# A change to a kernel

A Trainium2 kernel in raw Bass. Each change is traced through the code before it is run; then its result is given, and at the end why.

## The inputs

From the reference program:

~~~python
kernel_name = 'mk_lm_tower_d2_tok_ids768_r4_3ac4ac'
~~~

The reference program's inputs, by name, type and shape:

~~~text
x: int32 [128, 128]
L0_tok_emb: float32 [8000, 192]
L0_tok_norm_w: float32 [2, 192]
L0_tok_in_proj_w: float32 [2, 192, 768]
L0_tok_conv_w: float32 [2, 384, 1, 4]
L0_tok_conv_b: float32 [2, 384]
L0_tok_x_proj_w: float32 [2, 384, 44]
L0_tok_dt_proj_w: float32 [2, 12, 384]
L0_tok_dt_proj_b: float32 [2, 384]
L0_tok_A_log: float32 [2, 384, 16]
L0_tok_D: float32 [2, 384]
L0_tok_out_proj_w: float32 [2, 384, 192]
L0_attn_W_in: float32 [192, 768]
L0_attn_conv_w: float32 [384, 1, 4]
L0_attn_conv_b: float32 [384]
L0_attn_W_x: float32 [384, 44]
L0_attn_W_dt: float32 [12, 384]
L0_attn_b_dt: float32 [384]
L0_attn_A_log: float32 [384, 16]
L0_attn_D: float32 [384]
L0_attn_W_out: float32 [384, 192]
L0_ffn_Wqk: float32 [192, 384]
L0_ffn_bqk: float32 [384]
L0_ffn_Wv: float32 [3, 192, 64]
L0_ffn_bv: float32 [3, 64]
L0_ffn_conv_w: float32 [64, 1, 3]
L0_ffn_conv_b: float32 [64]
L0_ffn_glob: float32 [4, 64]
L0_ffn_pos_bias: float32 [64, 64]
L0_ffn_Wg1: float32 [192, 32]
L0_ffn_bg1: float32 [32]
L0_ffn_Wg2: float32 [32, 3]
L0_ffn_bg2: float32 [3]
L0_ffn_Wp: float32 [192, 192]
L0_ffn_bp: float32 [192]
L1_attn_Wq: float32 [192, 192]
L1_attn_bq: float32 [192]
L1_attn_Wk: float32 [192, 192]
L1_attn_bk: float32 [192]
L1_attn_Wv: float32 [192, 192]
L1_attn_bv: float32 [192]
L1_attn_Wo: float32 [192, 192]
L1_attn_bo: float32 [192]
L1_ffn_in_weight: float32 [768, 192]
L1_ffn_in_bias: float32 [768]
L1_ffn_out_weight: float32 [768, 192]
~~~

## The kernel

This version passes the check below. Parts that the changes do not touch are left out, as marked.

~~~python
from contextlib import ExitStack
import concourse.bass as bass
from concourse import mybir
F32, BF16 = mybir.dt.float32, mybir.dt.bfloat16
U32 = mybir.dt.uint32
ALU, ACT, AX = mybir.AluOpType, mybir.ActivationFunctionType, mybir.AxisListType
P = 128
# ... lines 8 to 33 stand in the diff
QK, QK_COPY = (11, 12, 13, 14), (12, 13, 14, 15)
EV, EV_BIAS, QC = (15, 16), (16, 17), 18
# ... lines 36 to 44 left out
def upto(i, per, k):
    value = i * per + k
    return max(value, 0) if isinstance(value, int) else value
class Silent:
    def wait_ge(self, *_):
        return self
    def matmul(self, *_, **__):
        return self
    def transpose(self, *_, **__):
        return self
    def then_inc(self, *_):
        return self
def tower(nc, A, out, scratch):
    B, T = 128, 128
    V_, C = A["emb"].shape
    SEQS = 4
    S = 2
    ROUNDS = B // (SEQS * S)
    N = SEQS * T
    KC, CH = 96, C // 96
    DI = A["out_w"].shape[1]
    MB = DI // P
    L = 3
    NS = A["A_log"].shape[2]
# ... lines 69 to 77 stand in the diff
    HID_ = A["ffn_wi"].shape[1]
# ... lines 79 to 86 stand in the diff
    with ExitStack() as ctx:
        def sb(name, shape, dt=F32):
            return ctx.enter_context(nc.sbuf_tensor(name, shape, dt))
        def sem(name):
            return ctx.enter_context(nc.semaphore(name))
        in_w = sb("in_w", [KC, L, CH, 2 * DI])
        norm_w = sb("norm_w", [KC, 2, CH])
        conv_w = sb("conv_w", [P, L, MB, 4])
        conv_b = sb("conv_b", [P, L, MB])
        x_w = sb("x_w", [P, L, MB, XD])
# ... lines 97 to 102 stand in the diff
        gate1_w = sb("gate1_w", [KC, CH, 32])
        gate1_b = sb("gate1_b", [32, 1])
# ... lines 105 to 119 left out
        v_b = sb("v_b", [P, H, DH + 1])
# ... lines 121 to 125 left out
        ident = sb("ident", [P, P])
        identb = sb("identb", [P, P], BF16)
        causal = sb("causal", [P, SEQS, P], BF16)
# ... lines 129 to 147 stand in the diff
        fetched = sb("fetched", [P, SEQS, C])
# ... lines 149 to 164 left out
        g1 = qk[0:32, 5, :]
# ... lines 166 to 187 stand in the diff
        dve_link, act_link, pool_link = map(sem, ("dve_link", "act_link", "pool_link"))
        weights = [
            (in_w[:, 0:2], A["in_w"].rearrange("l (k p) n -> p l k n", p=KC)),
# ... lines 191 to 228 left out
        for to, name in ((q_w, "Wq"), (k_w, "Wk")):
# ... lines 230 to 232 left out
        for to, name in ((q_b, "bq"), (k_b, "bk")):
# ... lines 234 to 242 left out
        ctx.enter_context(nc.allow_non_contiguous_dma(reason="small vectors, loaded once"))
        def scans(part):
            return part != "last"
        def scanned_before(part, k):
            return not (part == "first" and k <= 0)
        def posts(part, k):
            return scanned_before(part, k) and (part != "last" or k == 0)
        def group_of(k):
            return k // SLOTS, k % SLOTS % S, k % SLOTS // S
        def tail_at(part, k, beat):
# ... lines 253 to 256 left out
            return (-1, 0, k * BEATS + BEATS - TAIL0 + beat) if k < 2 else (-1, 1, (k - 2) * BEATS + beat)
# ... lines 258 to 265 stand in the diff
            per = fills["loop"]
            start = {"first": 0, "loop": fills["first"] - per, "last": fills["first"] - per}[part]
# ... lines 268 to 273 left out
        def bank_of(part, i, key):
            n = fill_no(part, i, key)
            return n % SIDE, upto(0 if part == "first" else i, fills["loop"] // SIDE, n // SIDE + 1)
        def last_in_banks(part, i, keys, own=None):
            latest = {}
            for n in [fill_no(part, i, key) for key in keys] + ([] if own is None else [fill_no(part, i, own) - SIDE]):
                if part != "first" or n >= 0:
                    latest[n % SIDE] = max(latest.get(n % SIDE, n), n)
            return [(x, upto(0 if part == "first" else i, fills["loop"] // SIDE, n // SIDE + 1)) for x, n in sorted(latest.items())]
        parts = (("first", -1, SLOTS), ("loop", 0, SLOTS), ("last", 0, 5))
        def tensor_program(pe, part, i, numbering=False):
            place = places[part]
            count = [0]
            def fill(name, after=()):
                if numbering:
                    place[name] = fills[part]
                    fills[part] += 1
                    return bank[0], full[0]
                for x, value in last_in_banks(part, i, after, name):
                    pe.wait_ge(free[x], value)
                x, _ = bank_of(part, i, name)
                return bank[x], full[x]
            def turn(name, src, after=()):
# ... lines 297 to 300 left out
                ins.then_inc(filled, 1)
            def from_xT(name, src, weight, m, after=()):
                tile, filled = fill(name, after)
                for k in range(CH):
                    ins = pe.matmul(tile[0:m, :], weight(k), src[:, k, :], start=k == 0, stop=k == CH - 1)
                ins.then_inc(filled, 1)
            def to_tokens(name, src, weight, p, cols=C, after=()):
                tile, filled = fill(name, after)
                for b in range(2 * p, 2 * p + 2):
                    to = tile[:, (b % 2) * cols:(b % 2 + 1) * cols]
# ... lines 311 to 349 stand in the diff
                    p = OUT.index(beat)
                    pe.wait_ge(y_free, upto(i, SLOTS * MB, k * MB))
                    tile, filled = fill((0, k, "out", p))
# ... lines 353 to 356 left out
                    ins.then_inc(filled, 1)
            def before(k, beat):
# ... lines 359 to 368 left out
                if beat == XPROJ:
                    pe.wait_ge(u_ready, upto(i, SLOTS, k + 1))
                    tile, filled = fill(name + ("x",))
# ... lines 372 to 396 stand in the diff
                    pe.wait_ge(t_xn, upto(i, 2 * 3, t * 3 + x + 1))
                    turn(name + ("xT", x, k), mixed)
            def turned(name, x):
                return [name + ("xT", x, k) for k in range(CH)]
            def attend(name, beat, count, at_score, at_pt, at_av, scores, width, t0):
# ... lines 402 to 405 left out
                if a is not None:
                    tile, filled = fill(name + ("pT", t0 + a), [name + ("score", t0 + a)])
# ... lines 408 to 473 left out
            def mlp(name, beat, t):
# ... lines 475 to 478 left out
                if beat in FFN:
                    p = FFN.index(beat)
                    pe.wait_ge(hid_ready, upto(i, 2, t + 1))
                    tile, filled = fill(name + ("ffn", p))
# ... lines 483 to 486 left out
                    ins.then_inc(filled, 1)
            for name_, first, last in parts:
                if name_ != part:
# ... lines 490 to 497 stand in the diff
                            before(k, beat)
# ... lines 499 to 507 left out
        for part in places:
# ... lines 509 to 515 left out
        def _(pe):
            pe.wait_ge(set_up, 1)
# ... lines 518 to 522 left out
            tensor_program(pe, "last", ROUNDS)
        def sync_program(sp, part, i):
            def wait_free(*keys):
# ... lines 526 to 558 stand in the diff
                            wait_free((r, s, "ffn", 0), (r, s, "ffn", 1))
                            sp.dma_start(out.rearrange("(g b) t c -> g t b c", b=SEQS)[i * S + (r * S + s)], ht[s][:, :, :]).then_inc(stored, 16)
        @block.sync
        def _(sp):
            sp.sem_inc(stored, 16)
            sp.dma_start(ids, A["ids"]).then_inc(ids_loaded, 16)
            for to, src in weights:
                sp.dma_start(to, src).then_inc(loaded, 16)
            sp.wait_ge(consts_dve, 1)
            for to, src in padded:
                sp.dma_start(to, src).then_inc(loaded, 16)
            sync_program(sp, "first", 0)
            with sp.Fori(1, ROUNDS) as i:
# ... lines 572 to 580 stand in the diff
                links[0] += 1
                ins.then_inc(pool_link, 1)
                pool.wait_ge(pool_link, links[0] if part == "first" else
                             upto(i, POOL_LINKS[1], POOL_LINKS[0] - POOL_LINKS[1] + links[0]))
            def next_rows(g):
                pool.sem_inc(gate_pool, 1)
# ... lines 587 to 589 left out
                pool.sem_inc(gate_pool, 1)
                for b in range(SEQS):
# ... lines 592 to 615 stand in the diff
                    link(pool.tensor_tensor(step[:, x, :], step[:, x, :], mean_var[:, x, :, 1], ALU.add))
                    pool.sem_inc(gate_pool, 1)
                    return pool.tensor_scalar(var[:, x, :], step[:, x, :], EPS, None, ALU.add)
                pool.sem_inc(gate_pool, 1)
                return pool.tensor_scalar(var[:, x, :], mean_var[:, x, :, 1], EPS, None, ALU.add)
            def normalise(x, rms, to, src):
                link(pool.tensor_tensor(step[:, x, :], var[:, x, :], rstd[:, x, :], ALU.mult))
                link(pool.tensor_tensor(step[:, x, :], step[:, x, :], rstd[:, x, :], ALU.mult))
                pool.sem_inc(gate_pool, 1)
# ... lines 625 to 634 left out
            def before(k, beat):
                k += 1
                r, s, l = group_of(k)
                if beat == NORM_VAR:
                    pool.wait_ge(stat_ready, upto(i, SLOTS, k + 1))
# ... lines 640 to 646 stand in the diff
                    pool.wait_ge(h_moved, upto(i, SLOTS, k - 1))
                    pool.sem_inc(gate_pool, 1)
                    pool.tensor_copy(h[s][:, :, :], fetched[:, :, :]).then_inc(h_copied, 1)
                    pool.wait_ge(h_copied, upto(i, 2, g + 1))
                    next_rows(g + 1)
# ... lines 652 to 658 stand in the diff
                    add_eps(1, False).then_inc(t_var, 1)
# ... lines 660 to 662 left out
                if beat == T_BIAS and x < 2:
                    pool.wait_ge(t_xn, upto(i, 2 * 3, t * 3 + x + 1))
                    pool.tensor_tensor(ht[s][:, :, :], ht[s][:, :, :],
                                       (ep_b, o_b)[x][:, :].unsqueeze(1).broadcast_to([P, SEQS, C]), ALU.add).then_inc(t_biased, 1)
            for name_, first, last in parts:
                if name_ != part:
# ... lines 669 to 683 stand in the diff
                            r, s, beat_ = at
# ... lines 685 to 688 left out
        def _(pool):
# ... lines 690 to 718 left out
        def scalar_program(act, part, i):
            links = [0]
            def link(ins):
                links[0] += 1
                ins.then_inc(act_link, 1)
                act.wait_ge(act_link, links[0] if part == "first" else
                            upto(i, ACT_LINKS[1], ACT_LINKS[0] - ACT_LINKS[1] + links[0]))
            def take(name):
                x, value = bank_of(part, i, name)
                act.wait_ge(full[x], value)
                return bank[x], free[x]
            def emptied(*names):
                for x, value in last_in_banks(part, i, names):
                    act.wait_ge(free[x], value)
# ... lines 733 to 754 stand in the diff
            def before(k, beat):
                k += 1
                r, s, l = group_of(k)
# ... lines 758 to 761 left out
                if beat in TURNED:
                    kk = TURNED.index(beat)
                    copy(name + ("xT", kk), xT[:, kk, :], KC)
                if beat in IN_COPY:
# ... lines 766 to 772 stand in the diff
                    else:
                        copy(name + ("in", m), gate[s][:, m - MB, :])
                if beat == SILU:
                    emptied(*[name + ("in", m) for m in range(2 * MB)])
                    act.activation(u[:, :, :], u[:, :, :], ACT.Silu).then_inc(u_ready, 1)
# ... lines 778 to 803 stand in the diff
                    root(1).then_inc(t_rstd, 1)
                if beat in T_TURNED:
                    kk = T_TURNED.index(beat)
                    copy(name + ("xT", x, kk), t_xT[:, kk, :], KC)
            def attend(name, beat, count, at_exps, at_copy, t, t0):
                a = units(beat, at_exps, count)
                if a is not None:
                    tile, freed = take(name + ("score", t0 + a))
                    act.wait_ge(least_ready, upto(i, 2 * TAIL_UNITS, t * TAIL_UNITS + t0 + a + 1))
                    for b in range(SEQS):
                        ins = act.activation(probs[(t0 + a) % 2][:, b, :], tile[:, b * P:(b + 1) * P], ACT.Exp,
                                             bias=least[:, (t0 + a) % UNITS, b:b + 1], scale=-1.0)
# ... lines 816 to 856 left out
            for name_, first, last in parts:
                if name_ != part:
# ... lines 859 to 866 stand in the diff
                            r, s, beat_ = at
# ... lines 868 to 873 left out
        def _(act):
            act.wait_ge(loaded, LOADED)
            act.wait_ge(log_a_capped, 1)
            act.activation(decay[:, :, :, :], decay[:, :, :, :], ACT.Exp).then_inc(log_a, 1)
# ... lines 878 to 884 left out
        def vector_program(dve, part, i):
            links = [0]
            def link(ins):
                links[0] += 1
                ins.then_inc(dve_link, 1)
                dve.wait_ge(dve_link, links[0] if part == "first" else
                            upto(i, DVE_LINKS[1], DVE_LINKS[0] - DVE_LINKS[1] + links[0]))
            def take(name):
                x, value = bank_of(part, i, name)
                dve.wait_ge(full[x], value)
                return bank[x], free[x]
            def emptied(*names):
# ... lines 897 to 912 stand in the diff
            def post(k, beat):
                r, s, l = group_of(k - 1)
                if beat in Y:
# ... lines 916 to 922 stand in the diff
                    if p == 0 and l == 0:
# ... lines 924 to 926 left out
                    tile, freed = take((0, k, "out", p))
                    add_to(ht[s] if l == 2 else h[s], h[s], tile, p).then_inc(freed, 1)
                    if p == 1:
                        emptied((0, k, "out", 0), (0, k, "out", 1))
                        dve.sem_inc(h_moved, 1)
# ... lines 932 to 939 left out
            def before(k, beat):
# ... lines 941 to 950 left out
                if beat in CONV:
                    m = CONV.index(beat)
                    tile, freed = take(name + ("in", m))
                    x = tile[:, :].rearrange("p (b t) -> p b t", t=T)
                    acc = u[:, m, :].rearrange("p (b t) -> p b t", t=T)
                    dve.wait_ge(tap_ready, upto(i, SLOTS * MB, k * MB + m + 1))
                    for lag in range(1, 4):
                        ins = dve.scalar_tensor_tensor(out=acc[:, :, lag:T], in0=x[:, :, 0:T - lag],
                                                       scalar=conv_w[:, l, m, 3 - lag:4 - lag],
                                                       in1=acc[:, :, lag:T], op0=ALU.mult, op1=ALU.add)
                        if lag < 3:
                            link(ins)
# ... lines 963 to 969 stand in the diff
                    dve.tensor_tensor(delta[s][:, m, :], log, delta[s][:, m, :], ALU.add).then_inc(delta_ready, 1)
            def norm(x, beat, s):
                if beat in T_STAT:
                    half = T_STAT.index(beat)
# ... lines 974 to 976 left out
            def values(name, p, bias, cols):
                tile, freed = take(name + (p,))
                dve.tensor_tensor(vv[:, 2 * p:2 * p + 2, 0:cols], tile[:, 0:2 * cols].rearrange("p (b c) -> p b c", b=2),
                                  bias.unsqueeze(1).broadcast_to([P, 2, cols]), ALU.add).then_inc(freed, 1)
# ... lines 981 to 1004 left out
            def top_two(name, beat, t):
# ... lines 1006 to 1022 left out
                if beat == TOP[2]:
                    p0, p1, p2 = (s_[2][:, :, e] for e in range(E))
                    ge, lt, left = s_[4], s_[5], s_[6]
                    for x, (a, b) in enumerate(((p0, p1), (p0, p2), (p1, p2))):
                        dve.tensor_tensor(ge[:, :, x], a, b, ALU.is_ge)
                        ins = dve.tensor_tensor(lt[:, :, x], a, b, ALU.is_lt)
# ... lines 1029 to 1070 left out
            for name_, first, last in parts:
                if name_ != part:
                    continue
                for k in range(first, last):
# ... lines 1075 to 1080 stand in the diff
                            before(k, beat)
                        at = tail_at(part, k, beat)
# ... lines 1083 to 1090 left out
        def _(dve):
            dve.memset(q_w[:, :, :, :], 0.0)
            dve.memset(k_w[:, :, :, :], 0.0)
            dve.memset(q_b[:, :], 0.0)
            dve.memset(k_b[:, :], 0.0)
# ... lines 1096 to 1105 stand in the diff
            dve.tensor_scalar(wrap, idf, 0.0, float(V_), ALU.is_lt, ALU.mult).then_inc(consts_dve, 1)
            dve.wait_ge(consts_dve, 3)
            dve.tensor_tensor(idf, idf, wrap, ALU.add).then_inc(consts_dve, 1)
            dve.wait_ge(consts_dve, 4)
            dve.tensor_scalar(rows[:, 0:B], idf, 0.0, float(V_ - 1), ALU.max, ALU.min).then_inc(rows_ready, 1)
            dve.wait_ge(loaded, LOADED)
            dve.tensor_scalar(decay[:, :, :, :], decay[:, :, :, :], LARGEST_LOG, None, ALU.min).then_inc(log_a_capped, 1)
# ... lines 1113 to 1115 left out
            dve.tensor_scalar(q_b[:, :], q_b[:, :], -(DH ** -0.5), None, ALU.mult)
            dve.tensor_scalar(qk_b[:, 0:1], qk_b[:, 0:1], -(HD ** -0.5), None, ALU.mult)
# ... lines 1118 to 1124 stand in the diff
                loop_links = vector_program(dve, "loop", i)
            vector_program(dve, "last", ROUNDS)
# ... lines 1127 to 1141 left out
def kernel(**inputs):
# ... lines 1143 to 1148 left out
    for name, given in _INS.items():
# ... lines 1150 to 1152 left out
        A[name] = nc.dram_tensor(f"in_{name}_dram", a.shape, _mybir.dt.from_np(a.dtype), kind="ExternalInput").ap()
    out = nc.dram_tensor("out_0_dram", (128, 128, 192), _mybir.dt.float32, kind="ExternalOutput").ap()
    scratch = nc.dram_tensor("bc_dram", (2, 2, 16, 512), _mybir.dt.float32, kind="Internal").ap()
# ... lines 1156 to 1158 left out
~~~

## The check

Each version is built for the chip and then run in the instruction-level simulator with its race detector on. The run must end, and the outputs must be finite and agree with the reference within bounds. A version can fail by a data race, a semaphore race, a deadlock, NaN or inf, wrong values, a read of memory that it has not written, or a refusal by the build. The simulator fills memory that was never written with NaN and refuses most reads of bytes that still belong to an earlier tile. The race detector takes semaphore waits and drains, with what follows from them, as order. Queue order serves between TensorE's matmuls and transposes, except in the row-tile case below; on another engine it does not order a compute instruction's write after an earlier compute instruction's read, whatever the distance. It also counts as data races, when nothing orders them, two engines on one PSUM bank and 32-partition quadrant, reads included; two matmuls from different row tiles of one tiling mode into one bank and quadrant; and two Pool instructions in which different Q7 cores both read or both write the same 16 partitions, the cores being counted from each operand's start partition. A wait on an engine's compute instruction covers its earlier compute instructions. Most reads of SBUF or PSUM bytes last written under another tensor's name are refused, padding included.

## Change 1, to the kernel above

~~~diff
--- before.py
+++ after.py
@@ -8,26 +8,27 @@
 EPS = 1e-5
 MASKED = 3.0e38
 LARGEST_LOG = 80.0
+LEAST_RATE, ENDLESS = 1.0e-30, 200.0
 EXP_SET = "natural_log_exp_and_others"
 DVE_LINKS = (120, 160)
 ACT_LINKS = (29, 30)
 POOL_LINKS = (42, 56)
 BEATS = 48
-Y = (0, 1, 3)
-OUT = (5, 6)
-RES = (6, 7)
-STAT = (7, 8)
-NORM_VAR, NORM_ROOT, NORM_X = 9, 10, 11
-TURN, TURNED = (12, 13), (13, 14)
-IN, IN_COPY, CONV = (14, 16, 18, 15, 17, 19), (15, 17, 19, 16, 18, 20), (16, 18, 20)
-SILU = 21
-NEXT_ROWS = 13
-XPROJ, XCOPY, BT, BTCOPY = 23, 24, 24, 25
-STORE = 25
-DT, DT_COPY, DT_EXP = (25, 27, 29), (26, 28, 30), (27, 29, 31)
-SOFT, WEIGHT, WT, WTCOPY = (29, 31, 33), (30, 32, 34), (32, 34, 36), (33, 35, 37)
-DIAG0, CLOAD0 = 41, 43
-TAIL0 = 11
+LEAD, LAG = 3, 4
+Y = (2, 3, 4)
+OUT = (6, 7)
+RES = (7, 8)
+STAT = (8, 9)
+NORM_VAR, NORM_ROOT, NORM_X = 10, 11, 12
+TURN, TURNED = (13, 14), (14, 15)
+IN, IN_COPY, CONV = (15, 17, 19, 16, 18, 20), (16, 18, 20, 17, 19, 21), (17, 19, 21)
+SILU = 22
+NEXT_ROWS = 14
+XPROJ, XCOPY = 24, 25
+STORE = 26
+DT, DT_COPY, DT_EXP = (26, 28, 30), (27, 29, 31), (28, 30, 32)
+SOFT, WEIGHT = (30, 32, 34), (31, 33, 35)
+TAIL0 = 12
 T_STAT, T_VAR, T_ROOT, T_X, T_BIAS, T_TURN, T_TURNED = (0, 1), 2, 3, 4, 5, (5, 6), (6, 7)
 EX, HE, ML = 0, 41, 106
 GATE, GATE_COPY, GATE2, TOP, TOP_EXP = 8, 9, 10, (11, 13, 15), (12, 14)
@@ -69,9 +70,7 @@
     R = A["dt_w"].shape[1]
     XD = R + 2 * NS
     SLOTS = S * L
-    PAIRS = NS // 2
-    CHUNKS = PAIRS * MB
-    assert 2 * CHUNKS == BEATS
+    assert NS * MB == BEATS
     E, HD = 3, 64
     H, DH, HG = 12, 16, 4
     HGS = H // HG
@@ -79,8 +78,8 @@
     FB = HID_ // P
     UNITS = 4
     GATHER = 16 * SEQS
-    DAS, HRS, CRS, DGS = 2, 3, 2, 2
-    INS, SIDE = 3, 2
+    HRS, ROWS = 4, 3
+    SIDE = 2
     TAIL_UNITS = E + H
     places = {"first": {}, "loop": {}, "last": {}}
     fills = {"first": 0, "loop": 0, "last": 0}
@@ -97,6 +96,7 @@
         dt_w = sb("dt_w", [R, L, DI])
         dt_b = sb("dt_b", [P, L, MB])
         decay = sb("decay", [P, L, MB, NS])
+        endless = sb("endless", [P, L * MB])
         skip = sb("skip", [P, L * MB])
         skips = sb("skips", [P, L * MB, P])
         out_w = sb("out_w", [P, L, MB, C])
@@ -129,19 +129,17 @@
         ones = sb("ones", [1, P])
         rows = sb("rows", [P, B + 2 * SEQS], U32)
         rows_now = sb("rows_now", [P, SEQS], U32)
-        dA = [sb(f"dA{x}", [P, SEQS, 2, T]) for x in range(DAS)]
-        dg = [sb(f"dg{x}", [P, SEQS, 2, T]) for x in range(DGS)]
-        state = [sb(f"state{x}", [P, SEQS, 2, T]) for x in range(HRS)]
-        cw = [sb(f"cw{x}", [P, SEQS, 2, T]) for x in range(CRS)]
+        state = [sb(f"state{x}", [P, MB, N]) for x in range(HRS)]
+        bw = [sb(f"bw{x}", [P, N]) for x in range(ROWS)]
+        cw = [sb(f"cw{x}", [P, N]) for x in range(ROWS)]
         delta = [sb(f"delta{s}", [P, MB, N]) for s in range(S)]
         gate = [sb(f"gate{s}", [P, MB, N]) for s in range(S)]
-        wT = [sb(f"wT{s}", [P, MB, N]) for s in range(S)]
+        w = [sb(f"w{s}", [P, MB, N]) for s in range(S)]
         u = sb("u", [P, MB, N])
-        w = sb("w", [P, MB, N])
-        bT = [sb(f"bT{s}", [P, PAIRS, SEQS, 2]) for s in range(S)]
+        spare = sb("spare", [P, MB, N])
         x_dbl = sb("x_dbl", [XD, N])
-        xT = w[:, :, :].rearrange("p m n -> p (m n)")[0:KC, 0:CH * N].rearrange("p (k n) -> p k n", n=N)
-        xn = [wT[s][:, :, :].rearrange("p m n -> p (m n)")[:, 0:SEQS * C].rearrange("p (b c) -> p b c", c=C)
+        xT = spare[:, :, :].rearrange("p m n -> p (m n)")[0:KC, 0:CH * N].rearrange("p (k n) -> p k n", n=N)
+        xn = [w[s][:, :, :].rearrange("p m n -> p (m n)")[:, 0:SEQS * C].rearrange("p (b c) -> p b c", c=C)
               for s in range(S)]
         h = [sb(f"h{s}", [P, SEQS, C]) for s in range(S)]
         ht = [sb(f"ht{s}", [P, SEQS, C]) for s in range(S)]
@@ -166,22 +164,23 @@
         hid = qk
         ids = probs[0][:, 0, :].bitcast(mybir.dt.int32)
         idf, wrap = probs[0][:, 1, :], probs[0][:, 2, :]
-        ins_ = [ctx.enter_context(nc.psum_tensor(f"in{x}", [P, 512], F32)) for x in range(INS)]
+        dA = [ctx.enter_context(nc.psum_tensor(f"dA{m}", [P, 512], F32)) for m in range(MB)]
         y_sum = [ctx.enter_context(nc.psum_tensor(f"y_sum{d}", [P, 512], F32)) for d in range(MB)]
         bank = [ctx.enter_context(nc.psum_tensor(f"side{x}", [P, 512], F32)) for x in range(SIDE)]
         loaded, ids_loaded, gathered, stored, bc_stored = map(sem, ("loaded", "ids_loaded", "gathered", "stored", "bc_stored"))
-        cw_loaded = [sem(f"cw_loaded{x}") for x in range(CRS)]
+        bw_loaded = [sem(f"bw_loaded{x}") for x in range(ROWS)]
+        cw_loaded = [sem(f"cw_loaded{x}") for x in range(ROWS)]
         consts, consts_dve, log_a_capped, log_a, set_up, diag_set, rows_ready, rows_picked = map(
             sem, ("consts", "consts_dve", "log_a_capped", "log_a", "set_up", "diag_set", "rows_ready", "rows_picked"))
         gate_pool, gate_dve, gate_sp = map(sem, ("gate_pool", "gate_dve", "gate_sp"))
         full = [sem(f"full{x}") for x in range(SIDE)]
         free = [sem(f"free{x}") for x in range(SIDE)]
-        exp_ready, in_ready, scanned, weighed, summed, diag_ready = map(
-            sem, ("exp_ready", "in_ready", "scanned", "weighed", "summed", "diag_ready"))
+        exp_ready, in_ready, scanned, first_weighed, weighed, summed = map(
+            sem, ("exp_ready", "in_ready", "scanned", "first_weighed", "weighed", "summed"))
         y_free, h_moved, h_copied = map(sem, ("y_free", "h_moved", "h_copied"))
         stat_ready, var_ready, rstd_ready, xn_ready = map(sem, ("stat_ready", "var_ready", "rstd_ready", "xn_ready"))
-        tap_ready, u_ready, gate_ready, soft_ready, delta_ready, w_ready = map(
-            sem, ("tap_ready", "u_ready", "gate_ready", "soft_ready", "delta_ready", "w_ready"))
+        tap_ready, u_ready, gate_ready, soft_ready, delta_ready, w_ready, delta_set = map(
+            sem, ("tap_ready", "u_ready", "gate_ready", "soft_ready", "delta_ready", "w_ready", "delta_set"))
         t_stat, t_var, t_rstd, t_xn, t_biased = map(sem, ("t_stat", "t_var", "t_rstd", "t_xn", "t_biased"))
         top_in, top_out, qc_ready, least_ready, hid_ready = map(
             sem, ("top_in", "top_out", "qc_ready", "least_ready", "hid_ready"))
@@ -258,8 +257,8 @@
         def units(beat, at, count):
             x, off = divmod(beat - at, UNIT)
             return x if off == 0 and 0 <= x < count else None
-        def ahead(beat):
-            return [x for x in ((0, 1, 2) if beat == 0 else (beat + 2,)) if x < BEATS]
+        def ahead(k, beat, lead):
+            return (k, beat + lead) if beat + lead < BEATS else (k + 1, beat + lead - BEATS)
         def behind(k, beat, lag):
             return (k, beat - lag) if beat >= lag else (k - 1, beat - lag + BEATS)
         def fill_no(part, i, key):
@@ -311,39 +310,21 @@
                     for k in range(CH):
                         ins = pe.matmul(to, src[:, k, b * T:(b + 1) * T], weight(k), start=k == 0, stop=k == CH - 1)
                 ins.then_inc(filled, 1)
-            def scan_inputs(k, beat):
-                _, s, l = group_of(k)
-                for x in ahead(beat):
-                    c, half = divmod(x, 2)
-                    pair, d = divmod(c, MB)
-                    if half == 0 and pair == 0 and not numbering:
-                        for x_, value in last_in_banks(part, i, [(k // SLOTS, k % SLOTS, "wT", d)]):
-                            pe.wait_ge(free[x_], value)
-                    if half == 0 and d == 0:
-                        pe.wait_ge(diag_ready, upto(i, SLOTS * PAIRS, k * PAIRS + pair + 1))
-                    pe.wait_ge(scanned, upto(i, SLOTS * BEATS, k * BEATS + x + 1 - INS))
-                    to = ins_[(k * BEATS + x) % INS]
-                    for b in (2 * half, 2 * half + 1):
-                        ins = pe.matmul(to[:, b % 2 * 256:(b % 2 + 1) * 256], wT[s][:, d, b * T:(b + 1) * T],
-                                        dg[(k * PAIRS + pair) % DGS][:, b, :, :].rearrange("p j t -> p (j t)"),
-                                        start=True, stop=True)
-                    ins.then_inc(in_ready, 1)
             def scan_sums(k, beat):
-                k, x = behind(k, beat, 3)
+                k, x = behind(k, beat, LAG)
                 if k < (0 if part == "first" else -1) or (part == "last" and k >= 0):
                     return
                 _, s, l = group_of(k)
-                c, j = divmod(x, 2)
-                pair, d = divmod(c, MB)
-                if j == 0:
-                    pe.wait_ge(weighed, upto(i, SLOTS * CHUNKS, k * CHUNKS + c + 1))
-                    if pair == 0:
-                        pe.wait_ge(y_free, upto(i, SLOTS * MB, (k - 1) * MB + d + 1))
-                        pe.matmul(y_sum[d][:, :], skips[:, l * MB + d, :], u[:, d, :], start=True, stop=False)
-                ins = pe.matmul(y_sum[d][:, :].rearrange("p (b t) -> p b t", t=T), ident[:, :],
-                                state[(k * CHUNKS + c) % HRS][:, :, j, :], start=False, stop=pair == PAIRS - 1 and j == 1)
-                if j == 1:
-                    ins.then_inc(summed, 1)
+                n, m = divmod(x, MB)
+                if n == 0:
+                    pe.wait_ge(y_free, upto(i, SLOTS * MB, (k - 1) * MB + m + 1))
+                    pe.matmul(y_sum[m][:, :], skips[:, l * MB + m, :], u[:, m, :], start=True, stop=False)
+                if m == 0:
+                    pe.wait_ge(first_weighed, upto(i, SLOTS * NS, k * NS + n + 1))
+                else:
+                    pe.wait_ge(weighed, upto(i, SLOTS * NS * 2, (k * NS + n) * 2 + m))
+                pe.matmul(y_sum[m][:, :], ident[:, :], state[n % HRS][:, m, :], start=False, stop=n == NS - 1
+                          ).then_inc(summed, 1)
             def post(k, beat):
                 _, s, l = group_of(k - 1)
                 if beat in OUT:
@@ -372,25 +353,11 @@
                     for m in range(MB):
                         ins = pe.matmul(tile[0:XD, :], x_w[:, l, m, :], u[:, m, :], start=m == 0, stop=m == MB - 1)
                     ins.then_inc(filled, 1)
-                if beat == BT:
-                    tile, filled = fill(name + ("bT",))
-                    for b in range(SEQS):
-                        for m in range(MB):
-                            ins = pe.matmul(tile[:, b * NS:(b + 1) * NS], u[:, m, b * T:(b + 1) * T],
-                                            x_w[:, l, m, R:R + NS], start=m == 0, stop=m == MB - 1)
-                    ins.then_inc(filled, 1)
                 if beat in DT:
                     m = DT.index(beat)
                     tile, filled = fill(name + ("dt", m), [name + ("x",)])
                     pe.matmul(tile[:, :], dt_w[:, l, m * P:(m + 1) * P], x_dbl[0:R, :], start=True, stop=True
                               ).then_inc(filled, 1)
-                if beat in WT:
-                    m = WT.index(beat)
-                    pe.wait_ge(w_ready, upto(i, SLOTS * MB, k * MB + m + 1))
-                    tile, filled = fill(name + ("wT", m))
-                    for b in range(SEQS):
-                        ins = pe.transpose(tile[:, b * T:(b + 1) * T], w[:, m, b * T:(b + 1) * T], ident[:, :])
-                    ins.then_inc(filled, 1)
             def norm_turned(name, x, beat, t):
                 if beat in T_TURN:
                     k = T_TURN.index(beat)
@@ -490,8 +457,6 @@
                     continue
                 for k in range(first, last):
                     for beat in range(BEATS):
-                        if k >= 0 and scans(part):
-                            scan_inputs(k, beat)
                         if posts(part, k):
                             post(k, beat)
                         if part != "last":
@@ -526,33 +491,36 @@
                 for x, value in last_in_banks(part, i, keys):
                     sp.wait_ge(free[x], value)
                     sp.sem_inc(gate_sp, 1)
-            def load_weights(k, pair):
+            def load_inputs(k, n):
                 _, s, _ = group_of(k)
-                piece = k * PAIRS + pair
-                if pair == 0:
-                    sp.wait_ge(bc_stored, upto(i, 32 * SLOTS, 32 * (k + 1)))
+                if n == 0:
+                    sp.wait_ge(bc_stored, upto(i, 16 * SLOTS, 16 * (k + 1)))
                     sp.sem_inc(gate_sp, 1)
-                sp.wait_ge(weighed, upto(i, SLOTS * CHUNKS, (piece + 1 - CRS) * MB))
+                row = k * NS + n
+                sp.wait_ge(in_ready, upto(i, SLOTS * BEATS, (row + 1 - ROWS) * MB))
                 sp.sem_inc(gate_sp, 1)
-                sp.dma_start(cw[piece % CRS][:, :, :, :].rearrange("p b j t -> p (b j t)"),
-                             scratch[s:s + 1, 1].rearrange("o n t -> o (n t)")[:, pair * 1024:(pair + 1) * 1024].broadcast_to([P, 1024])
-                             ).then_inc(cw_loaded[piece % CRS], 16)
+                sp.dma_start(bw[row % ROWS][:, :], scratch[s:s + 1, 0, n, :].broadcast_to([P, N])).then_inc(bw_loaded[row % ROWS], 16)
+            def load_outputs(k, n):
+                _, s, _ = group_of(k)
+                row = k * NS + n
+                sp.wait_ge(first_weighed, upto(i, SLOTS * NS, row + 1 - ROWS))
+                sp.sem_inc(gate_sp, 1)
+                sp.wait_ge(weighed, upto(i, SLOTS * NS * 2, (row + 1 - ROWS) * 2))
+                sp.sem_inc(gate_sp, 1)
+                sp.dma_start(cw[row % ROWS][:, :], scratch[s:s + 1, 1, n, :].broadcast_to([P, N])).then_inc(cw_loaded[row % ROWS], 16)
             for name_, first, last in parts:
                 if name_ != part:
                     continue
                 for k in range(first, last):
                     for beat in range(BEATS):
-                        if k >= 0 and scans(part) and beat % 6 == 1 and beat // 6 + 1 < PAIRS:
-                            load_weights(k, beat // 6 + 1)
+                        for load, early in ((load_inputs, LEAD + 5), (load_outputs, 3)):
+                            k_, x = ahead(k, beat, early)
+                            if part != "last" and k_ >= 0 and x % MB == 0:
+                                load(k_, x // MB)
                         if part != "last" and beat == STORE:
                             r, s, _ = group_of(k + 1)
                             wait_free((r, (k + 1) % SLOTS, "x"))
-                            for j in range(2):
-                                sp.dma_start(scratch[s, 1].rearrange("n t -> (n t)").rearrange("(q b j t) -> j q b t", b=SEQS, j=2, t=T)[j],
-                                             x_dbl[R + NS + j:XD:2, :].rearrange("q (b t) -> q b t", t=T)
-                                             ).then_inc(bc_stored, 16)
-                        if part != "last" and beat == CLOAD0:
-                            load_weights(k + 1, 0)
+                            sp.dma_start(scratch[s].rearrange("a n t -> (a n) t"), x_dbl[R:XD, :]).then_inc(bc_stored, 16)
                         at = tail_at(part, k, beat)
                         if at is not None and at[2] - ML == OUTPUT:
                             r, s, _ = at
@@ -572,9 +540,10 @@
                 sync_program(sp, "loop", i)
             sync_program(sp, "last", ROUNDS)
             sp.wait_ge(stored, 16 * S * ROUNDS + 16)
-            sp.wait_ge(bc_stored, 32 * (SLOTS * ROUNDS + 1))
-            sp.wait_ge(cw_loaded[0], 16 * (SLOTS * ROUNDS * PAIRS // CRS + 1))
-            sp.wait_ge(cw_loaded[1], 16 * (SLOTS * ROUNDS * PAIRS // CRS))
+            sp.wait_ge(bc_stored, 16 * (SLOTS * ROUNDS + 1))
+            for x in range(ROWS):
+                sp.wait_ge(bw_loaded[x], 16 * len(range(x, SLOTS * ROUNDS * NS + 3, ROWS)))
+                sp.wait_ge(cw_loaded[x], 16 * len(range(x, SLOTS * ROUNDS * NS + 1, ROWS)))
         def pool_program(pool, part, i):
             links = [0]
             def link(ins):
@@ -592,24 +561,24 @@
                     pool.indirect_dma_start(out=fetched[:, b, :], out_offset=None, in_=A["emb"][:, :],
                                             in_offset=bass.IndirectOffsetOnAxis(ap=rows_now[:, b:b + 1], axis=0)
                                             ).then_inc(gathered, 16)
-            def weigh(k, c):
-                pair, d = divmod(c, MB)
-                pool.wait_ge(scanned, upto(i, SLOTS * BEATS, k * BEATS + 2 * c + 2))
-                if d == 0:
-                    pool.wait_ge(cw_loaded[pair % CRS], upto(i, 16 * SLOTS * PAIRS // CRS, 16 * ((k * PAIRS + pair) // CRS + 1)))
-                pool.tensor_tensor(state[c % HRS][:, :, :, :], state[c % HRS][:, :, :, :], cw[pair % CRS][:, :, :, :],
-                                   ALU.mult).then_inc(weighed, 1)
-            def diagonals(k, pair):
+            def make_input(k, x):
                 _, s, _ = group_of(k)
-                if pair == 0:
-                    x, value = bank_of(part, i, (k // SLOTS, k % SLOTS, "bT"))
-                    pool.wait_ge(free[x], value)
-                pool.wait_ge(in_ready, upto(i, SLOTS * BEATS, 2 * MB * (k * PAIRS + pair + 1 - DGS)))
-                pool.sem_inc(gate_pool, 1)
-                pool.affine_select(out=dg[pair % DGS][:, :, :, :].rearrange("p b j t -> p (b j) t"),
-                                   in_=bT[s][:, pair, :, :].rearrange("p b j -> p (b j)").unsqueeze(2).broadcast_to([P, SEQS * 2, T]),
-                                   compare_op=ALU.is_equal, fill=0.0, base=0, pattern=[[0, SEQS * 2], [-1, T]],
-                                   channel_multiplier=1).then_inc(diag_ready, 1)
+                n, m = divmod(x, MB)
+                row = k * NS + n
+                if n == 0:
+                    pool.wait_ge(w_ready, upto(i, SLOTS * MB, k * MB + m + 1))
+                if m == 0:
+                    pool.wait_ge(bw_loaded[row % ROWS], upto(i, 16 * SLOTS * NS // ROWS, 16 * (row // ROWS + 1)))
+                pool.wait_ge(summed, upto(i, SLOTS * BEATS, k * BEATS + x + 1 - HRS * MB))
+                pool.tensor_tensor(state[n % HRS][:, m, :], w[s][:, m, :], bw[row % ROWS][:, :], ALU.mult).then_inc(in_ready, 1)
+            def weigh(k, x):
+                n, m = divmod(x, MB)
+                row = k * NS + n
+                if m == 1:
+                    pool.wait_ge(cw_loaded[row % ROWS], upto(i, 16 * SLOTS * NS // ROWS, 16 * (row // ROWS + 1)))
+                pool.wait_ge(scanned, upto(i, SLOTS * BEATS, k * BEATS + x + 1))
+                pool.tensor_tensor(state[n % HRS][:, m, :], state[n % HRS][:, m, :], cw[row % ROWS][:, :], ALU.mult
+                                   ).then_inc(weighed, 1)
             def add_eps(x, rms):
                 if rms:
                     link(pool.tensor_tensor(step[:, x, :], mean_var[:, x, :, 0], mean_var[:, x, :, 0], ALU.mult))
@@ -640,7 +609,6 @@
                     add_eps(0, l < 2).then_inc(var_ready, 1)
                 if beat == NORM_X:
                     pool.wait_ge(rstd_ready, upto(i, SLOTS, k + 1))
-                    pool.wait_ge(in_ready, upto(i, SLOTS * BEATS, (k - 1) * BEATS))
                     normalise(0, l < 2, xn[s], h[s] if l else fetched).then_inc(xn_ready, 1)
                 if beat == NEXT_ROWS and l == 0:
                     g = 2 * r + s
@@ -652,7 +620,13 @@
                 if beat in WEIGHT:
                     m = WEIGHT.index(beat)
                     pool.wait_ge(delta_ready, upto(i, SLOTS * MB, k * MB + m + 1))
-                    pool.tensor_tensor(w[:, m, :], delta[s][:, m, :], u[:, m, :], ALU.mult).then_inc(w_ready, 1)
+                    pool.tensor_tensor(w[s][:, m, :], delta[s][:, m, :], u[:, m, :], ALU.mult).then_inc(w_ready, 1)
+                    if m == MB - 1:
+                        pool.wait_ge(w_ready, upto(i, SLOTS * MB, (k + 1) * MB))
+                        pool.sem_inc(gate_pool, 1)
+                        pool.tensor_copy(delta[s][:, :, :].rearrange("p m (b t) -> p m b t", t=T)[:, :, :, 0],
+                                         endless[:, l * MB:(l + 1) * MB].unsqueeze(2).broadcast_to([P, MB, SEQS])
+                                         ).then_inc(delta_set, 1)
             def norm_before(x, beat, t, s):
                 if beat == T_VAR:
                     pool.wait_ge(t_stat, upto(i, 2 * 3, t * 3 + x + 1))
@@ -669,15 +643,13 @@
                     continue
                 for k in range(first, last):
                     for beat in range(BEATS):
-                        if beat == 0 and posts(part, k):
-                            weigh(k - 1, CHUNKS - 1)
-                        if k >= 0 and scans(part) and beat and beat % 2 == 0:
-                            weigh(k, beat // 2 - 1)
-                        if k >= 0 and scans(part) and beat % 6 == 0 and beat // 6 + 1 < PAIRS:
-                            diagonals(k, beat // 6 + 1)
+                        k_, x = ahead(k, beat, LEAD)
+                        if part != "last" and k_ >= 0:
+                            make_input(k_, x)
+                        k_, x = behind(k, beat, 2)
+                        if x % MB and (scanned_before(part, k) if k_ < k else k >= 0) and (k_ < 0 or scans(part)):
+                            weigh(k_, x)
                         if part != "last":
-                            if beat == DIAG0:
-                                diagonals(k + 1, 0)
                             before(k, beat)
                         at = tail_at(part, k, beat)
                         if at is not None:
@@ -733,22 +705,16 @@
             def copy(name, to, parts_=P, func=ACT.Copy, cols=N, **how):
                 tile, freed = take(name)
                 act.activation(to, tile[0:parts_, 0:cols], func, **how).then_inc(freed, 1)
-            def decays(k, beat):
-                x = beat + 2
-                if x >= BEATS:
-                    k, x = k + 1, x - BEATS
-                elif k < 0:
-                    return
+            def decays(k, x):
                 _, s, l = group_of(k)
-                c, j = divmod(x, 2)
-                pair, d = divmod(c, MB)
-                n = 2 * pair + j
-                if j == 0:
-                    if pair == 0:
-                        act.wait_ge(delta_ready, upto(i, SLOTS * MB, k * MB + d + 1))
-                    act.wait_ge(scanned, upto(i, SLOTS * BEATS, k * BEATS + 2 * (c + 1 - DAS)))
-                act.activation(dA[c % DAS][:, :, j, 1:T], delta[s][:, d, :].rearrange("p (b t) -> p b t", t=T)[:, :, 1:T],
-                               ACT.Exp, scale=decay[:, l, d, n:n + 1]).then_inc(exp_ready, 1)
+                n, m = divmod(x, MB)
+                if n == 0:
+                    act.wait_ge(delta_set, upto(i, SLOTS, k + 1))
+                if m == 0:
+                    act.wait_ge(first_weighed, upto(i, SLOTS * NS, k * NS + n))
+                else:
+                    act.wait_ge(scanned, upto(i, SLOTS * BEATS, k * BEATS + x + 1 - MB))
+                act.activation(dA[m][:, :], delta[s][:, m, :], ACT.Exp, scale=decay[:, l, m, n:n + 1]).then_inc(exp_ready, 1)
             def root(x):
                 link(act.activation(log_var[:, x, :], var[:, x, :], ACT.Ln))
                 return act.activation(rstd[:, x, :], log_var[:, x, :], ACT.Exp, scale=-0.5)
@@ -766,7 +732,7 @@
                     m = IN_COPY.index(beat)
                     if m < MB:
                         if m == 0:
-                            act.wait_ge(summed, upto(i, SLOTS * CHUNKS, (k - 1) * CHUNKS + MB))
+                            act.wait_ge(summed, upto(i, SLOTS * BEATS, (k - 1) * BEATS + MB))
                         tile, _ = take(name + ("in", m))
                         act.activation(u[:, m, :], tile[:, :], ACT.Identity, bias=conv_b[:, l, m:m + 1],
                                        scale=conv_w[:, l, m, 3:4]).then_inc(tap_ready, 1)
@@ -778,26 +744,18 @@
                     act.activation(gate[s][:, :, :], gate[s][:, :, :], ACT.Silu).then_inc(gate_ready, 1)
                     act.preload_act_table_set(EXP_SET)
                 if beat == XCOPY:
-                    act.wait_ge(bc_stored, upto(i, 32 * SLOTS, 32 * k))
+                    act.wait_ge(bc_stored, upto(i, 16 * SLOTS, 16 * k))
                     copy(name + ("x",), x_dbl[:, :], XD)
-                if beat == BTCOPY:
-                    act.wait_ge(diag_ready, upto(i, SLOTS * PAIRS, (k - 1) * PAIRS))
-                    tile, freed = take(name + ("bT",))
-                    act.activation(bT[s][:, :, :, :], tile[:, 0:SEQS * NS].rearrange("p (b q j) -> p q b j", b=SEQS, j=2),
-                                   ACT.Copy).then_inc(freed, 1)
                 if beat in DT_COPY:
                     m = DT_COPY.index(beat)
                     tile, freed = take(name + ("dt", m))
                     act.activation(delta[s][:, m, :], tile[:, :], ACT.Relu, bias=dt_b[:, l, m:m + 1])
-                    act.activation(wT[s][:, m, :], tile[:, :], ACT.Abs, bias=dt_b[:, l, m:m + 1]).then_inc(freed, 1)
+                    act.activation(spare[:, m, :], tile[:, :], ACT.Abs, bias=dt_b[:, l, m:m + 1]).then_inc(freed, 1)
                 if beat in DT_EXP:
                     m = DT_EXP.index(beat)
                     emptied(name + ("dt", m))
-                    link(act.activation(wT[s][:, m, :], wT[s][:, m, :], ACT.Exp, scale=-1.0))
-                    act.activation(w[:, m, :], wT[s][:, m, :], ACT.Ln, bias=1.0).then_inc(soft_ready, 1)
-                if beat in WTCOPY:
-                    m = WTCOPY.index(beat)
-                    copy(name + ("wT", m), wT[s][:, m, :])
+                    link(act.activation(spare[:, m, :], spare[:, m, :], ACT.Exp, scale=-1.0))
+                    act.activation(w[s][:, m, :], spare[:, m, :], ACT.Ln, bias=1.0).then_inc(soft_ready, 1)
             def norm_turned(name, x, beat, t):
                 if beat == T_ROOT:
                     act.wait_ge(t_var, upto(i, 2 * 3, t * 3 + x + 1))
@@ -859,8 +817,10 @@
                     continue
                 for k in range(first, last):
                     for beat in range(BEATS):
+                        k_, x = ahead(k, beat, 2)
+                        if part != "last" and k_ >= 0:
+                            decays(k_, x)
                         if part != "last":
-                            decays(k, beat)
                             before(k, beat)
                         at = tail_at(part, k, beat)
                         if at is not None:
@@ -897,16 +857,18 @@
                 for x, value in last_in_banks(part, i, names):
                     dve.wait_ge(free[x], value)
             def scan(k, beat):
-                c, half = divmod(beat, 2)
-                if half == 0:
-                    dve.wait_ge(exp_ready, upto(i, SLOTS * BEATS, k * BEATS + beat + 2))
-                    dve.wait_ge(summed, upto(i, SLOTS * CHUNKS, k * CHUNKS + c + 1 - HRS))
+                n, m = divmod(beat, MB)
+                to = state[n % HRS][:, m, :]
                 dve.wait_ge(in_ready, upto(i, SLOTS * BEATS, k * BEATS + beat + 1))
-                here = slice(2 * half, 2 * half + 2)
-                dve.tensor_tensor_scan(out=state[c % HRS][:, here, :, :].rearrange("p b j t -> p (b j t)"),
-                                       data0=dA[c % DAS][:, here, :, :].rearrange("p b j t -> p (b j t)"),
-                                       data1=ins_[(k * BEATS + beat) % INS][:, :], initial=0.0,
+                dve.wait_ge(exp_ready, upto(i, SLOTS * BEATS, k * BEATS + beat + 1))
+                dve.tensor_tensor_scan(out=to if m else dA[0][:, :], data0=dA[m][:, :], data1=to, initial=0.0,
                                        op0=ALU.mult, op1=ALU.add).then_inc(scanned, 1)
+            def weigh(k, n):
+                row = k * NS + n
+                dve.wait_ge(cw_loaded[row % ROWS], upto(i, 16 * SLOTS * NS // ROWS, 16 * (row // ROWS + 1)))
+                dve.wait_ge(scanned, upto(i, SLOTS * BEATS, k * BEATS + n * MB + 1))
+                dve.tensor_tensor(state[n % HRS][:, 0, :], dA[0][:, :], cw[row % ROWS][:, :], ALU.mult
+                                  ).then_inc(first_weighed, 1)
             def add_to(to, before_, tile, p):
                 return dve.tensor_tensor(to[:, 2 * p:2 * p + 2, :], before_[:, 2 * p:2 * p + 2, :],
                                          tile[:, 0:2 * C].rearrange("p (b c) -> p b c", b=2), ALU.add)
@@ -916,7 +878,7 @@
                     d = Y.index(beat)
                     if d == 0:
                         dve.wait_ge(gate_ready, upto(i, SLOTS, k))
-                    dve.wait_ge(summed, upto(i, SLOTS * CHUNKS, k * CHUNKS - MB + d + 1))
+                    dve.wait_ge(summed, upto(i, SLOTS * BEATS, k * BEATS - MB + d + 1))
                     dve.tensor_tensor(gate[s][:, d, :], y_sum[d][:, :], gate[s][:, d, :], ALU.mult).then_inc(y_free, 1)
                 if beat in RES:
                     p = RES.index(beat)
@@ -963,7 +925,7 @@
                     ins.then_inc(freed, 1)
                 if beat in SOFT:
                     m = SOFT.index(beat)
-                    e, log = wT[s][:, m, :], w[:, m, :]
+                    e, log = spare[:, m, :], w[s][:, m, :]
                     dve.wait_ge(soft_ready, upto(i, SLOTS * MB, k * MB + m + 1))
                     link(dve.scalar_tensor_tensor(out=e, in0=e, scalar=-2.0, in1=e, op0=ALU.add, op1=ALU.mult))
                     link(dve.scalar_tensor_tensor(out=log, in0=e, scalar=-0.5, in1=log, op0=ALU.mult, op1=ALU.max))
@@ -1075,6 +1037,8 @@
                     for beat in range(BEATS):
                         if k >= 0 and scans(part):
                             scan(k, beat)
+                            if beat % MB == 1:
+                                weigh(k, beat // MB)
                         if posts(part, k):
                             post(k, beat)
                         if part != "last":
@@ -1096,10 +1060,7 @@
             dve.memset(ev_w[:, :, :, :], 0.0)
             dve.memset(v_w[:, :, :, :], 0.0)
             dve.memset(ev_b[:, :, :], 1.0)
-            dve.memset(v_b[:, :, :], 1.0)
-            for x in range(DAS):
-                ins = dve.memset(dA[x][:, :, :, 0:1], 0.0)
-            ins.then_inc(consts_dve, 1)
+            dve.memset(v_b[:, :, :], 1.0).then_inc(consts_dve, 1)
             dve.wait_ge(ids_loaded, 16)
             dve.tensor_copy(idf, ids).then_inc(consts_dve, 1)
             dve.wait_ge(consts_dve, 2)
@@ -1118,7 +1079,13 @@
             dve.tensor_scalar(qk_b[0:HD, 2:3], qk_b[0:HD, 2:3], -(HD ** -0.5), None, ALU.mult)
             dve.tensor_scalar(ec_b[:, :], ec_b[:, :], -(HD ** -0.5), None, ALU.mult)
             dve.wait_ge(log_a, 1)
-            dve.tensor_scalar(decay[:, :, :, :], decay[:, :, :, :], -1.0, None, ALU.mult).then_inc(set_up, 1)
+            dve.tensor_reduce(endless[:, :], decay[:, :, :, :].rearrange("p l m n -> p (l m) n"), AX.X, ALU.min).then_inc(consts_dve, 1)
+            dve.wait_ge(consts_dve, 5)
+            dve.tensor_scalar(endless[:, :], endless[:, :], LEAST_RATE, 1.0 / ENDLESS, ALU.max, ALU.mult).then_inc(consts_dve, 1)
+            dve.wait_ge(consts_dve, 6)
+            dve.reciprocal(endless[:, :], endless[:, :]).then_inc(consts_dve, 1)
+            dve.wait_ge(consts_dve, 7)
+            dve.tensor_scalar(decay[:, :, :, :], decay[:, :, :, :], LEAST_RATE, -1.0, ALU.max, ALU.mult).then_inc(set_up, 1)
             dve.wait_ge(set_up, 1)
             first_links = vector_program(dve, "first", 0)
             with dve.Fori(1, ROUNDS) as i:
~~~

### Trace

1. Hunks in order.
 - Constants: one-beat shift of most beats, LEAD=3, LAG=4, TAIL0=12, BT/WT/DIAG beats dropped.
 - Shapes: HRS=4, ROWS=3. `endless` is added.
 - Buffers: `state` 4×[P,3,512]; `bw` and `cw` 3 each; `w` per s; `spare` replaces the shared `w`; xn lives in w[s], xT in spare.
 - PSUM: dA[3] replaces ins_[3]. Semaphores bw_loaded, first_weighed and delta_set are new.
 - PE: scan_inputs, BT and WT removed; scan_sums per (n,m).
 - SP: load_inputs, load_outputs, a single store; final waits.
 - Pool: make_input, weigh, the delta t=0 write; the NORM_X wait is removed.
 - ACT: decays into dA; spare and w[s] in softplus.
 - DVE: scan, weigh, Y waits, SOFT names, set-up of endless and decay.

2. Space. PSUM: dA 3 + y_sum 3 + side 2 = 8 banks. SBUF removed: dA 8K, dg 8K, state 12K, cw 8K, wT 12K, w 6K, bT 0.5K = 54.5K. Added: state 24K, bw and cw 12K, w 12K, spare 6K, endless 36 bytes = 54K. The total shrinks.

3. Set-up. consts_dve reaches 1 (v_b), 2 (idf), 3 (wrap), 4 (add), then 5 (reduce), 6 (scale), 7 (reciprocal). Each in-place step follows a wait on its predecessor. The decay overwrite follows wait 7, which covers the reduce's read of decay. endless = 200/max(min rate, 1e-30), at most 2e32 and finite. Pool reads it after delta_ready, a later DVE instruction.

4. Does one scan over 512 columns leak between sequences? delta[:, :, b, 0] becomes endless, so the exponent is at most about -200 and fp32 exp gives 0. The scan therefore restarts at columns 0, 128, 256 and 384. The write follows `w_ready (k+1)*MB`, so w used the true delta. decays waits on delta_set for every n==0 tile. Values hold.

5. dA banks. ACT writes dA[m] for m>0 after `scanned >= k*48+x+1-3`, the previous scan of that m. For m=0 it waits first_weighed ≥ k*16+n, i.e. weigh of row n-1, the last reader of dA[0]. Trip k=0, x=3: first_weighed ≥ 1; x=4: scanned ≥ 2. At a slot change, x=0: first_weighed ≥ 16k. DVE waits exp_ready x+1 before reading. No two engines share a bank there unordered. The scan has one PSUM input (dA) and one SBUF input (`to`), so the one-PSUM-tensor rule on the Trainium skill's PSUM page is met; output is fp32.

6. State slots. make_input x waits summed ≥ k*48+x+1-12: the sum of the same m four rows back, and 16%4=0 keeps slots continuous across k. For m=0: Pool writes state, DVE scans it into dA[0], waits scanned k*48+3n+1, then writes state from dA[0]*cw. For m=1,2: the scan is in place, then Pool weighs after scanned x+1. PE waits first_weighed for m=0, or weighed (row*2+m). Row 0: weighed 1 for m=1, 2 for m=2. Counts agree.

7. Row loads. bw row r waits in_ready ≥ (r-2)*3, so row r-3 is consumed. cw row r waits first_weighed ≥ r-2 and weighed ≥ 2(r-2). Loop step: 96 rows/3 = 32, 512 per round. Row -1 in loop: slot 2, value 512i+0, global row 96i-1, correct. At k=5 of the last trip, beats 40, 43 and 46 load inputs 0, 1, 2 of the phantom slot and beat 45 loads output 0: the +3 and +1 in the final waits. One semaphore never carries two loads in flight, since each is consumed first.

8. scratch. Store K writes scratch[s] at beat 26 of K-1. Could K-2's loads still be reading? SP has by then waited on in_ready and first_weighed of slot K-1 rows, which follow bw and cw waits for all of K-2. Loads of K wait bc_stored 16(K+1); load_outputs(n=0) follows that on SP. The store has 32 rows on both sides.

9. Removed wait before NORM_X. xn[s] overlays w[s], read by Pool's own make_input for K-2, and Pool queue order would not serve. At beat 12 of k=K-1 Pool first runs make_input x=15, waiting summed ≥ (K-1)*48+4. That is past all of K-2's sums, hence its scans and in_ready. Ordered. PE's reads of xn precede ACT's Ln into w[s], since ACT takes both transposes first.

10. spare. xT is written at beats 14 and 15, read by the in-projections; ACT takes all six before Abs at 27. Next slot's xT must follow DVE SOFT's reads of e: ACT waited delta_set at beat 46, which follows w_ready and delta_ready. Exp is linked before Ln, and soft_ready follows Ln before DVE rewrites spare. Pool overwrites log in w[s] after delta_ready.

11. u, delta and gate. IN_COPY waits summed (k-1)*48+3: all three skip matmuls of the prior slot have read u, and all of slot k-2's sums are finished, so delta[s] is free, and y_free for gate[s] has passed too. u and delta[s] close on that one wait; gate[s] also needs ACT's take of the in-projection bank, which follows PE's output projection.

12. Deadlock. make_input x runs at beat x-3 and needs PE's sum from beat x-8. Scan x needs exp from ACT beat x-2, which needs a scan at x-3, or the weigh at DVE beat x-2, whose cw load was issued three beats before its row and needs a weigh two beats earlier. Sums at x+4 follow Pool's x+2. Y at 2,3,4 follows sums at beats 1,2,3; PE's first y_sum restart at 4 needs Y at 2. Lags point backwards. Fills lose four per slot, 24 per round: parity for SIDE=2 is kept.

13. Link totals. SOFT keeps its DVE links, Exp its ACT link; the new Pool code has none. DVE_LINKS, ACT_LINKS and POOL_LINKS therefore stand.

14. TAIL0=12 shortens the s=0 tail range by one, to beat 131. OUTPUT and lines 253–256 are left out, so whether the last beat is used cannot be read; no printed line shows a loss.

15. Weighing. No printed access lacks order. The riskiest is xn over w[s] after the removed in_ready wait; `pool.wait_ge(summed, ... x + 1 - HRS * MB)` in the same beat closes it. The forecast is a pass, with the unseen tail end as residual doubt.

Verdict before the run: it passes the check (chance of passing: 77 in 100).

### Result

The version passed the check.

## Why change 1 passed

A near version produced NaN or inf:

~~~text
NonfiniteError: dt.float32@delta0_set:[[1536, 128], [1, 512]]_scaled_and_biased has 512 nonfinite elements, 0.78125%
~~~

From that version to this one:

~~~diff
--- before.py
+++ after.py
@@ -9,5 +9,5 @@
 MASKED = 3.0e38
 LARGEST_LOG = 80.0
-LEAST_RATE, ENDLESS = 1.0e-36, 3.0e38
+LEAST_RATE, ENDLESS = 1.0e-30, 200.0
 EXP_SET = "natural_log_exp_and_others"
 DVE_LINKS = (120, 160)
@@ -97,4 +97,5 @@
         dt_b = sb("dt_b", [P, L, MB])
         decay = sb("decay", [P, L, MB, NS])
+        endless = sb("endless", [P, L * MB])
         skip = sb("skip", [P, L * MB])
         skips = sb("skips", [P, L * MB, P])
@@ -623,6 +624,8 @@
                     if m == MB - 1:
                         pool.wait_ge(w_ready, upto(i, SLOTS * MB, (k + 1) * MB))
-                        pool.memset(delta[s][:, :, :].rearrange("p m (b t) -> p (m b) t", t=T)[:, :, 0:1], ENDLESS
-                                    ).then_inc(delta_set, 1)
+                        pool.sem_inc(gate_pool, 1)
+                        pool.tensor_copy(delta[s][:, :, :].rearrange("p m (b t) -> p m b t", t=T)[:, :, :, 0],
+                                         endless[:, l * MB:(l + 1) * MB].unsqueeze(2).broadcast_to([P, MB, SEQS])
+                                         ).then_inc(delta_set, 1)
             def norm_before(x, beat, t, s):
                 if beat == T_VAR:
@@ -1077,4 +1080,10 @@
             dve.tensor_scalar(ec_b[:, :], ec_b[:, :], -(HD ** -0.5), None, ALU.mult)
             dve.wait_ge(log_a, 1)
+            dve.tensor_reduce(endless[:, :], decay[:, :, :, :].rearrange("p l m n -> p (l m) n"), AX.X, ALU.min).then_inc(consts_dve, 1)
+            dve.wait_ge(consts_dve, 5)
+            dve.tensor_scalar(endless[:, :], endless[:, :], LEAST_RATE, 1.0 / ENDLESS, ALU.max, ALU.mult).then_inc(consts_dve, 1)
+            dve.wait_ge(consts_dve, 6)
+            dve.reciprocal(endless[:, :], endless[:, :]).then_inc(consts_dve, 1)
+            dve.wait_ge(consts_dve, 7)
             dve.tensor_scalar(decay[:, :, :, :], decay[:, :, :, :], LEAST_RATE, -1.0, ALU.max, ALU.mult).then_inc(set_up, 1)
             dve.wait_ge(set_up, 1)
~~~

The whole 512-column scan now has to restart at each of four sequences. The old `memset` zeros in `dA` are gone. ACT computes every column as `ACT.Exp, scale=decay[:, l, m, n:n + 1]`, so column 0 needs a delta whose product with the rate is large enough to give zero and still finite.

The near version stored the constant 3.0e38 there. The rule comes from the message: it counts nonfinite elements in `scaled_and_biased`, the value before the function. A rate above about 1.13 takes 3.0e38 past the fp32 maximum. The access `[[1536, 128], [1, 512]]` is one m slice of `delta0`. Its 512 bad elements of 65536 equal 4 columns times 128 partitions, likely the four t=0 columns.

Here `endless` is 200 divided by the smallest clamped rate over n, per channel, layer and m. `pool.tensor_copy` writes it after `w_ready`. Every product is then -200 times (rate / least rate): at most -200, where exp is zero in fp32, and finite unless the ratio nears 1.7e36. Such weights were not run.

The ScalarE page gives exp(-Inf) as 0, so the near version's harm on a chip is unclear.

The trace in hindsight. The forecast was right. Step 4 came nearest to deciding it: it shows the exponent at or below -200, hence the restart. Step 3 bounds `endless` itself, "at most 2e32 and finite", which recounts as 200/1e-30. Neither step bounds the product with the largest rate, the quantity that broke the near version, so the closing reasons are incomplete there.

Recounted: the 4 sums in step 9, the 131 in step 14, the 24 fills in step 12 and the 54.5K against 54K in step 2 all hold.

Step 14 rested on left-out lines; the pass settles its doubt about the tail's end for the tested inputs. Step 15 chose xn over `w[s]` as riskiest; its closing line does order it.

To carry over. When a large stored value is meant to drive exp to zero, bound its product with the largest and the smallest scale: the value alone being finite is not enough, because the simulator checks the scaled input.
